# A change to a kernel

A Trainium2 kernel in raw Bass. Each change is traced through the code before it is run; then its result is given, and at the end why.

## The inputs

The reference program's inputs, by name, type and shape:

~~~text
L0_attn_x: float32 [8, 256, 256]
L0_attn_w_qkv: float32 [768, 256]
L0_attn_w_lr: float32 [6, 256]
L0_attn_w_o: float32 [256, 256]
L0_attn_w0: float32 [2, 128, 128]
L0_attn_w1: float32 [2, 128, 128]
L0_attn_w2: float32 [2, 128, 128]
L0_attn_o_norm_w: float32 [128]
L0_ffn_gate_w: float32 [16, 256]
L0_ffn_w13: float32 [16, 352, 256]
L0_ffn_w2: float32 [16, 256, 176]
L0_ffn_sw13: float32 [704, 256]
L0_ffn_sw2: float32 [256, 352]
L0_c: float32 [8, 256]
L0_wmod: float32 [256, 1536]
~~~

## The kernel

This version passes the check below. Parts that the changes do not touch are left out, as marked.

~~~python
import math
import struct
from contextlib import ExitStack
import concourse.bass as bass
from concourse import mybir
F32 = mybir.dt.float32
F32R = mybir.dt.float32r
BF16 = mybir.dt.bfloat16
ALU = mybir.AluOpType
ACT = mybir.ActivationFunctionType
AX = mybir.AxisListType
P = 128
B, L, D = 8, 256, 256
T = B * L
NT = T // P
TPB = L // P
BLK = 512
NBLK = T // BLK
KC = D // P
NH, HD = 2, 128
QKV = 3 * D
NLR = 3 * NH
NMAT = B * NH * 3
# ... lines 24 to 29 left out
CPG = 5
# ... lines 31 to 34 left out
LN_EPS = 1e-5
L2_EPS = 1e-5
BASE_LR = 0.01
BASE_LR_INV = BASE_LR + math.log(-math.expm1(-BASE_LR))
NS_COEFFS = [(4.0848, -6.8946, 2.927), (3.9505, -6.3029, 2.6377), (3.7418, -5.5913, 2.3037),
             (2.8769, -3.1427, 1.2046), (2.8366, -3.0525, 1.2012)]
NS_STEPS = len(NS_COEFFS)
SA, CA, GA, SB_, CB, GB = range(6)
# ... lines 43 to 47 left out
NS = [tuple(as_bf16(v) for v in abc) for abc in NS_COEFFS]
def build(nc, x_d, c_d, wmod_d, qkvw_d, w02_d, w1_d, wnat_d, wo_d, onw_d, gate_d, sel_d, ident_d, moew_d, out_d):
    ctx = ExitStack()
    with ctx:
# ... lines 52 to 61 left out
        def sb(name, shape, dt):
            n = 1
            for s in shape[1:]:
                n *= s
            return at(name, shape, dt, region(n * (2 if dt == BF16 else 4)))
        K16 = T * 2 * 4
# ... lines 68 to 71 left out
        R_qT = region(K16)
        R_kT = region(K16)
        R_vT = region(K16)
        R_dw = region(NMAT * P * 4)
        R_x1T = R_kT + NMAT * P * 4
        R_tmp = region(32768)
# ... lines 78 to 80 left out
        qk = at("qk", [P, 2 * NH, NT, P], F32, R_q)
        v = at("v", [P, NH, NT, P], F32, R_v)
        qT = at("qT", [P, NH, T], F32, R_qT)
        kT = at("kT", [P, NH, T], F32, R_kT)
        vT = at("vT", [P, NH, T], F32, R_vT)
        h1T = at("h1T", [P, KC, T], F32, R_dw)
        dw = at("dw", [P, NMAT, P], F32, R_dw)
        X = at("X", [P, NMAT, P], BF16, R_q)
        WT = at("WT", [P, NMAT, P], F32, R_kT)
        h2T = at("h2T", [P, KC, T], F32, R_qT)
        x1T = at("x1T", [P, KC, T], F32, R_x1T)
        h2hi = at("h2hi", [P, KC, T], F32R, R_x1T + K16)
        assert R_x1T + 2 * K16 == R_dw + NMAT * P * 4
        h2lo = at("h2lo", [P, KC, T], F32R, R_q)
        wog = at("wog", [P, B, NH, D], F32, R_wo)
        whi = [at("whi0", [P, CPG, WCOLS], F32R, R_k), at("whi1", [P, CPG, WCOLS], F32R, R_wo)]
        wlo = [at("wlo0", [P, CPG, WCOLS], F32R, R_v), at("wlo1", [P, CPG, WCOLS], F32R, R_x)]
        def carve(start, names):
            made, where = [], start
            for name, shape, dt in names:
                n = 2 if dt == BF16 else 4
                for s in shape[1:]:
                    n *= s
# ... lines 104 to 117 stand in the diff
        s_sb, hid, dhb, dgb, kl0, kl2, vl1 = ([tb[i], tb[7 + i]] for i in range(7))
        sg, u = tb[14], tb[15]
        (XT, Ar, Br), end = carve(R_tmp, [
            ("XT", [P, NMAT, P], BF16), ("Ar", [P, 2, BLK], BF16), ("Br", [P, 2, BLK], BF16)])
        assert end <= R_wo
        (g_sb, gh, osq, oT), end = carve(R_tmp, [
            ("g_sb", [P, 2, NH, L], F32), ("gh", [P, 2, NH, L], F32), ("osq", [P, 2, NH, L], F32), ("oT", [P, 2, NH, L], F32)])
        assert end <= R_tmp + 20480
        (ex, pe, top8, rep, msk, cmb, r1, r2, c3), end = carve(R_tmp, [
# ... lines 127 to 129 left out
        (sgm, am, pm, ahi, alo), end = carve(R_kT, [
            ("sgm", [P, 2, BLK], F32), ("am", [P, 2, BLK], F32), ("pm", [P, 3, BLK], F32)] + [
            ("ahi", [P, 3, BLK], F32R), ("alo", [P, 2, BLK], F32R)])
        assert end <= R_x1T
        (raw,), end = carve(R_tmp + 20480, [("raw", [P, 2, WCOLS], F32)])
        assert end <= R_wo
        ident = sb("ident", [P, P], F32)
        identb = sb("identb", [P, P], BF16)
        aI = sb("aI", [P, NS_STEPS, P], BF16)
# ... lines 139 to 145 left out
        scT = sb("scT", [P, KC, B], F32)
        modc = sb("modc", [P, 6, KC, B], F32)
        gab = sb("gab", [P, KC, B], F32)
        gsg = sb("gsg", [P, KC, B], F32)
        onw = sb("onw", [P, 1], F32)
# ... lines 151 to 161 stand in the diff
        lrs = sb("lrs", [P, NT, NLR], F32)
        lrq = sb("lrq", [P, NT, NLR], F32)
        lrp = sb("lrp", [P, NT, NLR], F32)
        lr = sb("lr", [P, NT, NLR], F32)
        fss = sb("fss", [P, NMAT], F32)
        fnb = sb("fnb", [P, NMAT], BF16)
        finv = sb("finv", [P, NMAT], F32)
# ... lines 169 to 175 stand in the diff
        oss = sb("oss", [P, NT * NH], F32)
        rr = sb("rr", [P, NT * NH], F32)
        mx = sb("mx", [P, NT], F32)
        sm = sb("sm", [P, NT], F32)
        junk = sb("junk", [P, P], F32)
        banks = [ctx.enter_context(nc.psum_tensor(f"ps{i}", [P, 2 * BLK], F32)) for i in range(4)]
# ... lines 182 to 191 stand in the diff
            "f_ps", "f_sd", "f_b", "f_inv", "x_init", "t_ps", "t_sb", "a_ps", "a_sb", "b_ps", "b_sb", "x_ps", "x_sb",
            "w_ok", "wt_ps", "wt_sb", "rss_ok", "ws_chain", "w_scale",
            "gh_ps", "g_ok", "gh_ok", "o_ps", "o_ok", "osq_ok", "oss_ps", "oss_v", "rr_ok", "y_ps", "x1a", "x1_ok",
            "x1t_ps", "x1t_ok", "stat2", "agg2", "var2", "rs2_ok", "xn2_ok", "tr2_ps", "h2_ok", "hi_ok", "lo_ok",
            "lg_ps", "rt", "rt_ex", "c3_ok", "c3_ps", "c3T_ok",
            "w_hi", "w_prep", "e_up", "e_sg", "e_a", "e_p", "e_hi", "e_lo", "e_dn", "y_acc")}
        block = ctx.enter_context(nc.Block())
        def bc(ap, n):
            return ap.to_broadcast(list(ap.shape[:-1]) + [n])
# ... lines 201 to 207 left out
            return bank(4 + i).rearrange("p (m d) -> p m d", d=P)
        def xt_ps(m):
            return bank(6 + m % 2).bitcast(BF16)[:, 0:BLK].rearrange("p (a d) -> p a d", d=P)
        def c3_ps(blk):
            return bank(4 + blk % 2).bitcast(BF16)[0:SPLITS * CROWS, 0:BLK]
# ... lines 213 to 220 stand in the diff
            sp.dma_start(sel[:, :, :], sel_d).then_inc(S["ld_sel"], 16)
            sp.wait_ge(S["dw_ps"], B)
            for j in range(CH):
                if j >= 2:
                    sp.wait_ge(S["w_prep"], j - 1)
                sp.dma_start(raw[:, j % 2, :], moew_d[:, j, :]).then_inc(S[f"ld_raw{j % 2}"], 16)
            for i in range(NBLK):
                sp.wait_ge(S["y_acc"], 2 * KC * ((NWG - 1) * NBLK + i + 1))
                sp.dma_start(out_d[:, :, i * BLK:(i + 1) * BLK], x1T[:, :, i * BLK:(i + 1) * BLK]).then_inc(S["st_out"], 16)
            sp.wait_ge(S["st_out"], 16 * NBLK)
        @block.gpsimd
        def _(po):
# ... lines 233 to 242 stand in the diff
                i, t = b % 2, b * TPB
                if b >= 2:
                    po.wait_ge(S["dw_ps"], b - 1)
                for h in range(NH):
                    for dst, j in ((kl0, 0), (kl2, 2)):
                        out = dst[i][:, :, :].rearrange("p (t h) d -> p t h d", h=NH)[:, :, h, :]
                        po.tensor_tensor(out, qk[:, NH + h, t:t + TPB, :], bc(lr[:, t:t + TPB, 3 * h + j:3 * h + j + 1], P),
                                         ALU.mult).then_inc(S["b_kl"], 1)
                po.wait_ge(S["b_u"], b + 1)
                po.tensor_tensor(u[:, :, :], s_sb[i][:, :, :], u[:, :, :], ALU.subtract).then_inc(S["b_ds"], 1)
            def split_weights(j):
                wg, c = divmod(j, CPG)
                if c == 0:
                    if wg == 0:
                        po.wait_ge(S["x_init"], NGRP)
                        po.wait_ge(S["dw_ps"], B)
                    elif wg == 1:
                        po.wait_ge(S["y_ps"], NT)
                        po.wait_ge(S["tr2_ps"], B)
                    else:
                        po.wait_ge(S["e_dn"], (wg - 1) * NBLK * CPG)
                po.wait_ge(S[f"ld_raw{j % 2}"], 16 * (j // 2 + 1))
                po.tensor_copy(whi[wg % 2][:, c, :], raw[:, j % 2, :]).then_inc(S["w_hi"], 1)
                po.wait_ge(S["w_hi"], j + 1)
                po.tensor_tensor(wlo[wg % 2][:, c, :], raw[:, j % 2, :], whi[wg % 2][:, c, :].bitcast(F32),
                                 ALU.subtract).then_inc(S["w_prep"], 1)
            for j in range(CPG):
                split_weights(j)
            for g in range(NGRP):
                po.wait_ge(S["x_sb"], NGRP * (NS_STEPS - 1) + g + 1)
                wv = dw[:, g * MPG:(g + 1) * MPG, :]
                po.tensor_tensor(wv, wv, X[:, g * MPG:(g + 1) * MPG, :], ALU.add).then_inc(S["w_ok"], 1)
# ... lines 275 to 289 stand in the diff
                b = s - 1
                if b >= 0:
                    po.wait_ge(S["oss_v"], b + 1)
                    po.tensor_tensor(rr[:, 4 * b:4 * b + 4], oss[:, 4 * b:4 * b + 4], mhalf[:, :], ALU.pow).then_inc(S["rr_ok"], 1)
                if s + 2 < B:
                    row_scales(s + 2)
                if b >= 0:
                    t = TPB * b
                    po.wait_ge(S["var2"], b + 1)
                    po.tensor_tensor(rstd[:, t:t + TPB], var2[:, t:t + TPB], mhalf[:, 0:TPB], ALU.pow).then_inc(S["rs2_ok"], 1)
            for j in range(CPG, CH):
# ... lines 301 to 345 stand in the diff
                    m = b * 6 + h * 3
                    if h == 0:
                        ac.wait_ge(S["dw_ps"], b + 1)
                    ac.activation(dw[:, m:m + 3, :], bank(6 + h)[:, 0:3 * P].rearrange("p (a d) -> p a d", d=P),
                                  ACT.Copy).then_inc(S["dw_sb"], 1)
            def grad_squares(b):
                ac.wait_ge(S["xb_ok"], b + 1)
                for m in range(b * 6, b * 6 + 6):
                    if m:
                        ac.wait_ge(S["f_ss"], m)
                    ac.activation(junk[:, :], X[:, m, :], ACT.Square, bias=zero[:, :], accum_out=fss[:, m:m + 1]).then_inc(S["f_ss"], 1)
            for b in range(B):
# ... lines 358 to 361 left out
                ac.activation(s_sb[i][:, :, :], gate_ps(i), ACT.Sigmoid, bias=zero[:, :]).then_inc(S["sig"], 1)
# ... lines 363 to 376 left out
            ac.activation(fnb[:, :], bank(0)[:, 0:NMAT], ACT.Sqrt, bias=zero[:, :]).then_inc(S["f_sd"], 1)
            for g in range(NGRP):
                ac.wait_ge(S["t_ps"], g + 1)
                ac.activation(XT[:, g * MPG:(g + 1) * MPG, :], xt_ps(g), ACT.Copy).then_inc(S["t_sb"], 1)
            for r in range(NGRP * NS_STEPS + 2):
                n = r
                if n < NGRP * NS_STEPS:
# ... lines 384 to 386 left out
                    ac.activation(Ar[:, n % 2, :], bank(n % 2), ACT.Copy, scale=NS[n // NGRP][1]).then_inc(S["a_sb"], 1)
                n = r - 2
                if n >= 0:
                    g = n % NGRP
                    ac.wait_ge(S["x_ps"], n + 1)
                    ac.activation(X[:, g * MPG:(g + 1) * MPG, :], bank(4 + n % 2).rearrange("p (a d) -> p a d", d=P),
                                  ACT.Copy).then_inc(S["x_sb"], 1)
            def row_squares(b):
                ac.wait_ge(S["w_ok"], (6 * b + 5) // MPG + 1)
                for m in range(6 * b, 6 * b + 6):
                    if m:
                        ac.wait_ge(S["rss_ok"], m)
                    ac.activation(junk[:, :], dw[:, m, :], ACT.Square, bias=zero[:, :], accum_out=rows[:, m:m + 1]).then_inc(S["rss_ok"], 1)
            row_squares(0)
            row_squares(1)
            for s in range(B + 3):
                b = s - 1
                if 0 <= b < B:
# ... lines 405 to 407 left out
                    ac.activation(osq[:, b % 2, :, :], oT[:, b % 2, :, :], ACT.Square, bias=zero[:, :]).then_inc(S["osq_ok"], 1)
                b = s
                if b < B:
                    ac.wait_ge(S["gh_ps"], b + 1)
                    ac.wait_ge(S["w_scale"], b + 1)
                    if b >= 2:
                        ac.wait_ge(S["gh_ok"], NH * (b - 1))
                    for h in range(NH):
                        ac.activation(g_sb[:, b % 2, h, :], bank(2)[:, h * L:(h + 1) * L], ACT.Silu,
                                      scale=wsc[:, b, 3 * h:3 * h + 1], bias=zero[:, :]).then_inc(S["g_ok"], 1)
                b = s - 3
                if b >= 0:
# ... lines 420 to 425 stand in the diff
                    ac.wait_ge(S["h2_ok"], KC * (b + 1))
                    ac.activation(h2hi[:, :, tok], h2T[:, :, tok], ACT.Copy).then_inc(S["hi_ok"], 1)
                for b in (2 * s + 2, 2 * s + 3):
                    if b < B:
                        row_squares(b)
                b = s - 2
                if 0 <= b < B:
                    ac.wait_ge(S["x1t_ps"], b + 1)
                    ac.wait_ge(S["rss_ok"], NMAT)
                    ac.activation(x1T[:, :, b * L:(b + 1) * L], bank(6).rearrange("p (c t) -> p c t", c=KC), ACT.Copy).then_inc(S["x1t_ok"], 1)
            ac.wait_ge(S["rt"], 2)
            ac.activation(ex[:, :, :], ex[:, :, :], ACT.Exp, bias=zero[:, :]).then_inc(S["rt_ex"], 1)
            for blk in range(NBLK):
                ac.wait_ge(S["c3_ps"], blk + 1)
                ac.activation(c3T[:, blk * BLK:(blk + 1) * BLK], c3_ps(blk), ACT.Copy).then_inc(S["c3T_ok"], 1)
            NU = NWG * NBLK * CPG
            def high(n):
# ... lines 443 to 445 left out
                ac.activation(ahi[:, n % 3, :], pm[:, n % 3, :], ACT.Copy).then_inc(S["e_hi"], 1)
            for n in range(NU):
# ... lines 448 to 450 left out
                ac.activation(sgm[:, n % 2, :], bank(n % 2), ACT.Silu, bias=zero[:, :]).then_inc(S["e_sg"], 1)
                if n >= 1:
                    high(n - 1)
            high(NU - 1)
# ... lines 455 to 515 stand in the diff
                pe_.wait_ge(S["b_dg"], b + 1)
                pe_.wait_ge(S["b_kl"], 4 * (b + 1))
                pe_.wait_ge(S["b_vl"], 4 * (b + 1))
                if b >= 1:
                    pe_.wait_ge(S["dw_sb"], NH * b)
                for h in range(NH):
                    for j, (left, right) in enumerate(((dgb, kl0), (vl1, hid), (dhb, kl2))):
                        for tl in range(TPB):
                            last = mm(bank(6 + h)[:, j * P:(j + 1) * P], left[i][:, tl * NH + h, :], right[i][:, tl * NH + h, :],
                                      start=(tl == 0), stop=(tl == TPB - 1))
                last.then_inc(S["dw_ps"], 1)
            for b in range(B):
                i = b % 2
                if b < 2:
                    pe_.wait_ge(S["at_sb_v"], NBLK * NH)
                    pe_.wait_ge(S["at_sb_a"], 2 * NBLK * NH)
# ... lines 532 to 544 left out
            mm(bank(0)[:, 0:NMAT], ones[:, :], fss[:, :], start=True, stop=True).then_inc(S["f_ps"], 1)
# ... lines 546 to 673 left out
            def down(n):
                wg, blk, c = n // (NBLK * CPG), n // CPG % NBLK, n % CPG
# ... lines 676 to 684 left out
            def up(n):
                wg, blk, c = n // (NBLK * CPG), n // CPG % NBLK, n % CPG
# ... lines 687 to 689 left out
                if wg == 0 and c == 0:
                    pe_.wait_ge(S["lo_ok"], BLK // L * (blk + 1))
# ... lines 692 to 700 left out
            def combine(n):
                wg, blk, c = n // (NBLK * CPG), n // CPG % NBLK, n % CPG
                mm(bank(4 + n % 2), sel[:, wg * CPG + c, :], c3T[:, blk * BLK:(blk + 1) * BLK], start=True, stop=True).then_inc(S["e_up"], 1)
# ... lines 704 to 706 left out
            for blk in range(NBLK):
                if blk >= 2:
                    pe_.wait_ge(S["c3T_ok"], blk - 1)
                for i in range(4):
                    last = pe_.transpose(c3_ps(blk)[:, i * P:(i + 1) * P], c3[:, blk * 4 + i, :], identb[:, :])
                last.then_inc(S["c3_ps"], 1)
            pe_.wait_ge(S["c3T_ok"], NBLK)
            pe_.wait_ge(S["ld_sel"], 16)
# ... lines 715 to 722 left out
        def _(ve):
            ve.memset(zero[:, :], 0.0).then_inc(S["const"], 1)
            ve.memset(eps[:, :], LN_EPS).then_inc(S["const"], 1)
            ve.memset(ones[:, :], 1.0).then_inc(S["const"], 1)
# ... lines 727 to 749 stand in the diff
                ve.wait_ge(done, base + 2)
# ... lines 751 to 797 stand in the diff
                nonlocal n_c
                n_c += 1
                ins.then_inc(S["lr_c"], 1)
                ve.wait_ge(S["lr_c"], n_c)
            step(ve.tensor_scalar(lrp[:, :, :], lra[:, :, :], 2.0, None, ALU.add))
            step(ve.reciprocal(lrp[:, :, :], lrp[:, :, :]))
            step(ve.tensor_tensor(lrs[:, :, :], lra[:, :, :], lrp[:, :, :], ALU.mult))
            step(ve.tensor_tensor(lrq[:, :, :], lrs[:, :, :], lrs[:, :, :], ALU.mult))
            step(ve.tensor_scalar(lrp[:, :, :], lrq[:, :, :], 1.0 / 15, None, ALU.mult))
            for k in (13, 11, 9, 7, 5, 3):
                step(ve.scalar_tensor_tensor(out=lrp[:, :, :], in0=lrp[:, :, :], scalar=1.0 / k, in1=lrq[:, :, :], op0=ALU.add, op1=ALU.mult))
# ... lines 809 to 818 stand in the diff
            for b in range(B):
                i = b % 2
                ve.wait_ge(S["sig"], b + 1)
                if b >= 2:
# ... lines 823 to 825 left out
                ve.tensor_tensor(sg[:, :, :], s_sb[i][:, :, :], gate_ps(i), ALU.mult).then_inc(S["b_sg"], 1)
                ve.wait_ge(S["b_sg"], b + 1)
                ve.scalar_tensor_tensor(out=u[:, :, :], in0=s_sb[i][:, :, :], scalar=-1.0, in1=sg[:, :, :], op0=ALU.add, op1=ALU.mult).then_inc(S["b_u"], 1)
                ve.tensor_tensor(hid[i][:, :, :], sg[:, :, :], hid_ps(i), ALU.mult).then_inc(S["b_hid"], 1)
                ve.tensor_tensor(dhb[i][:, :, :], sg[:, :, :], dh_ps(i), ALU.mult).then_inc(S["b_dhb"], 1)
                ve.wait_ge(S["b_ds"], b + 1)
                ve.tensor_tensor(dgb[i][:, :, :], u[:, :, :], hid_ps(i), ALU.mult).then_inc(S["b_t"], 1)
                ve.wait_ge(S["b_t"], b + 1)
                ve.tensor_tensor(dgb[i][:, :, :], dgb[i][:, :, :], dh_ps(i), ALU.mult).then_inc(S["b_dg"], 1)
# ... lines 835 to 838 left out
            ve.tensor_scalar(fnb[:, :], fnb[:, :], 1e-7, None, ALU.add).then_inc(S["f_b"], 1)
            ve.wait_ge(S["f_b"], 1)
            ve.reciprocal(finv[:, :], fnb[:, :]).then_inc(S["f_inv"], 1)
            ve.wait_ge(S["f_inv"], 1)
            for g in range(NGRP):
                Xg = X[:, g * MPG:(g + 1) * MPG, :]
                ve.tensor_tensor(Xg, Xg, bc(finv[:, g * MPG:(g + 1) * MPG].rearrange("p (a o) -> p a o", o=1), P), ALU.mult).then_inc(S["x_init"], 1)
            NR = NGRP * NS_STEPS
            for r in range(NR + 5):
                n = r - 1
                if 0 <= n < NR:
# ... lines 850 to 853 left out
                    ve.scalar_tensor_tensor(out=Br[:, n % 2, :], in0=bank(2 + n % 2), scalar=c_ / (b_ * b_), in1=Ar[:, n % 2, :],
                                            op0=ALU.mult, op1=ALU.add).then_inc(S["b_sb"], 1)
# ... lines 856 to 865 left out
            for s in range(B + 3):
                b = s - 1
                if 0 <= b < B:
# ... lines 869 to 871 left out
                    for h in range(NH):
                        ve.tensor_scalar(oT[:, b % 2, h, :], bank(4)[:, h * L:(h + 1) * L], wsc[:, b, 3 * h + 1:3 * h + 2],
                                         None, ALU.mult).then_inc(S["o_ok"], 1)
                b = s
                if b < B:
                    ve.wait_ge(S["w_scale"], b + 1)
                    if b >= 2:
                        ve.wait_ge(S["o_ps"], b - 1)
                    for h in range(NH):
                        ve.wait_ge(S["g_ok"], NH * b + h + 1)
                        ve.scalar_tensor_tensor(out=gh[:, b % 2, h, :], in0=bank(3)[:, h * L:(h + 1) * L], scalar=wsc[:, b, 3 * h + 2:3 * h + 3],
                                                in1=g_sb[:, b % 2, h, :], op0=ALU.mult, op1=ALU.mult).then_inc(S["gh_ok"], 1)
                b = s - 1
                if 0 <= b < B:
                    cols = slice(4 * b, 4 * b + 4)
                    ve.wait_ge(S["oss_ps"], b + 1)
                    ve.tensor_scalar(oss[:, cols], bank(7)[:, cols], 1.0 / HD, LN_EPS, ALU.mult, ALU.add).then_inc(S["oss_v"], 1)
                b = s - 2
                if 0 <= b < B:
                    ve.wait_ge(S["rs2_ok"], b + 1)
                    ve.wait_ge(S["x1t_ps"], b + 1)
                    for t in range(b * TPB, (b + 1) * TPB):
                        ve.tensor_scalar(x[:, t, :], x[:, t, :], mv[:, t, 0:1], rstd[:, t:t + 1], ALU.subtract, ALU.mult).then_inc(S["xn2_ok"], 1)
                b = s - 1
                if 0 <= b < B:
                    ve.wait_ge(S["rr_ok"], b + 1)
                    tiles = range(b * TPB, (b + 1) * TPB)
                    for h, done in enumerate(("x1a", "x1_ok")):
                        for t in tiles:
                            ve.wait_ge(S["y_ps"] if h == 0 else S["x1a"], t + 1)
                            ve.scalar_tensor_tensor(out=x[:, t, :], in0=bank(5 * (t % TPB))[:, h * D:(h + 1) * D], scalar=rr[:, t * NH + h:t * NH + h + 1],
                                                    in1=x[:, t, :], op0=ALU.mult, op1=ALU.add).then_inc(S[done], 1)
                    for t in tiles:
                        ve.wait_ge(S["x1_ok"], t + 1)
                        ve.bn_stats(st[:, t, :], x[:, t, :]).then_inc(S["stat2"], 1)
# ... lines 907 to 910 left out
                    ve.tensor_scalar(var2[:, b * TPB:(b + 1) * TPB], mv[:, b * TPB:(b + 1) * TPB, 1], LN_EPS, None, ALU.add).then_inc(S["var2"], 1)
# ... lines 912 to 959 left out
            def add_y(q):
                blk = q % NBLK
# ... lines 962 to 983 left out
def kernel(**inputs):
# ... lines 985 to 991 left out
    wnat = np.stack([m[h] for h in range(NH) for m in (w0, w1, w2)], 1)
# ... lines 993 to 1027 left out
~~~

## The check

Each version is built for the chip and then run in the instruction-level simulator with its race detector on. The run must end, and the outputs must be finite and agree with the reference within bounds. A version can fail by a data race, a semaphore race, a deadlock, NaN or inf, wrong values, a read of memory that it has not written, or a refusal by the build. The simulator fills memory that was never written with NaN and refuses most reads of bytes that still belong to an earlier tile. The race detector takes semaphore waits and drains, with what follows from them, as order. Queue order serves between TensorE's matmuls and transposes, except in the row-tile case below; on another engine it does not order a compute instruction's write after an earlier compute instruction's read, whatever the distance. It also counts as data races, when nothing orders them, two engines on one PSUM bank and 32-partition quadrant, reads included; two matmuls from different row tiles of one tiling mode into one bank and quadrant; and two Pool instructions in which different Q7 cores both read or both write the same 16 partitions, the cores being counted from each operand's start partition. A wait on an engine's compute instruction covers its earlier compute instructions. Most reads of SBUF or PSUM bytes last written under another tensor's name are refused, padding included.

## Change 1, to the kernel above

~~~diff
--- before.py
+++ after.py
@@ -104,14 +104,12 @@
                 made.append(at(name, shape, dt, where))
                 where += (n + 31) // 32 * 32
             return made, where
-        (wmod, xn, sq, ohot, garow, gaab, gasg), end = carve(R_tmp, [
+        (wmod, xn, sq, ohot, garow, gaab, gasg, woT, wnat), end = carve(R_tmp, [
             ("wmod", [P, KC, 6 * D], F32), ("xn", [P, 4, D], F32), ("sq", [P, 2, BLK], F32), ("ohot", [B, B, P], F32),
-            ("garow", [B, D], F32), ("gaab", [B, D], F32), ("gasg", [B, D], F32)])
+            ("garow", [B, D], F32), ("gaab", [B, D], F32), ("gasg", [B, D], F32), ("woT", [P, NH, D], F32), ("wnat", [P, 6, P], F32)])
         assert end <= R_wo
-        (qkvw,), end = carve(R_qT, [("qkvw", [P, KC, QKV + NLR], F32)])
-        assert end <= R_kT
-        (woT, wnat), end = carve(end, [("woT", [P, NH, D], F32), ("wnat", [P, 6, P], F32)])
-        assert end <= R_kT
+        (qkvw,), end = carve(R_dw + K16, [("qkvw", [P, KC, QKV + NLR], F32)])
+        assert end <= R_tmp
         names = [(f"{n}{i}", [P, 4, P], F32) for i in range(2) for n in ("s_", "hid", "dhb", "dgb", "kl0", "kl2", "vl1")]
         tb, end = carve(R_tmp, names + [("sg", [P, 4, P], F32), ("u", [P, 4, P], F32)])
         assert end <= R_wo
@@ -151,11 +149,13 @@
         eps = sb("eps", [P, 1], F32)
         zero = sb("zero", [P, 1], F32)
         wss = sb("wss", [P, 6], F32)
+        wnorm = sb("wnorm", [P, 6], F32)
         st = sb("st", [P, NT, 6], F32)
         mv = sb("mv", [P, NT, 2], F32)
         rstd = sb("rstd", [P, NT], F32)
         var2 = sb("var2", [P, NT], F32)
         ss = sb("ss", [P, 2 * NH, NT], F32)
+        qkn = sb("qkn", [P, 2 * NH, NT], F32)
         rn = sb("rn", [P, 2 * NH, NT], F32)
         lrz = sb("lrz", [P, NT, NLR], F32)
         lra = sb("lra", [P, NT, NLR], F32)
@@ -169,7 +169,7 @@
         rows = sb("rows", [P, NMAT], F32)
         rowsn = sb("rowsn", [P, NMAT], F32)
         rowsi = sb("rowsi", [P, NMAT], F32)
-        half = sb("half", [P, 6], F32)
+        half = sb("half", [P, 16], F32)
         mhalf = sb("mhalf", [P, 4], F32)
         mone = sb("mone", [P, 6], F32)
         wsc = sb("wsc", [P, B, 6], F32)
@@ -182,10 +182,10 @@
         def bank(i):
             return banks[i // 2][:, (i % 2) * BLK:(i % 2 + 1) * BLK]
         S = {n: sem(n) for n in (
-            "ld_x0", "ld_x1", "ld_mod", "ld_qkv", "ld_c", "ld_wn", "ld_w", "ld_sel", "ld_raw0", "ld_raw1", "st_out",
-            "const", "silu_c", "mod_ps", "mod_sb", "mod_ok", "ohot_ok", "ga_ps", "ga_sb", "ga_ok", "gb_ps", "gb_done", "wn_ss",
-            "stat1", "stat", "sd", "rs_ok", "xn_ok", "tr_ps", "h1_ok",
-            "qkv_ps", "qk_sb", "v_sb", "sq_ok", "ss_ok", "nrm", "nrm_ok", "sc_k", "sc_q", "at_ps", "at_sb_a", "at_sb_v",
+            "ld_xa", "ld_xb", "ld_xc", "ld_mod", "ld_mod2", "ld_id", "ld_qkv", "ld_c", "ld_wn", "ld_w", "ld_sel", "ld_raw0", "ld_raw1", "st_out",
+            "const", "silu_c", "mod_ps", "mod_sb", "mod_ok", "ohot_ok", "ga_ps", "ga_sb", "ga_ok", "wo_ok", "gb_ps", "gb_done", "wn_ss", "wn_ok",
+            "stat1", "agg1", "var1", "rs_ok", "xn_ok", "tr_ps", "h1_ok",
+            "qkv_ps", "qk_sb", "v_sb", "sq_ok", "ss_ok", "nrm", "nrm_e", "nrm_ok", "sc_k", "sc_q", "at_ps", "at_sb_a", "at_sb_v",
             "lr_z", "lr_e", "lr_c", "lr_ok",
             "up_ps", "sig", "b_sg", "b_u", "b_ds", "b_dhb", "b_hid", "b_t", "b_dg", "b_kl", "b_vl", "dw_ps", "dw_sb",
             "xb_ok", "f_ss",
@@ -213,8 +213,9 @@
         @block.sync
         def _(sp):
             sp.dma_start(cT[:, :, :], c_d).then_inc(S["ld_c"], 16)
-            sp.dma_start(wmod[:, :, :], wmod_d).then_inc(S["ld_mod"], 16)
-            sp.dma_start(x[:, NT // 2:, :], x_d[:, NT // 2:, :]).then_inc(S["ld_x1"], 16)
+            sp.dma_start(x[:, 0:4, :], x_d[:, 0:4, :]).then_inc(S["ld_xa"], 16)
+            sp.dma_start(x[:, 4:8, :], x_d[:, 4:8, :]).then_inc(S["ld_xb"], 16)
+            sp.dma_start(x[:, 8:, :], x_d[:, 8:, :]).then_inc(S["ld_xc"], 16)
             sp.dma_start(w02[:, :, :], w02_d).then_inc(S["ld_w"], 16)
             sp.dma_start(w1s[:, :, :], w1_d).then_inc(S["ld_w"], 16)
             sp.dma_start(gatew[:, :, :], gate_d).then_inc(S["ld_w"], 16)
@@ -233,10 +234,24 @@
             po.dma_start(wnat[:, :, :], wnat_d).then_inc(S["ld_wn"], 16)
             po.dma_start(woT[:, :, :], wo_d).then_inc(S["ld_wn"], 16)
             po.dma_start(onw[:, :], onw_d).then_inc(S["ld_wn"], 16)
-            po.wait_ge(S["nrm_ok"], 1)
-            for t in range(NT):
-                q_t = qk[:, 0:NH, t, :]
-                po.tensor_tensor(q_t, q_t, bc(rn[:, 0:NH, t:t + 1], P), ALU.mult).then_inc(S["sc_q"], 1)
+            po.wait_ge(S["const"], 6)
+            def inverse_deviation(blk):
+                po.wait_ge(S["var1"], blk + 1)
+                po.tensor_tensor(rstd[:, blk * 4:blk * 4 + 4], var2[:, blk * 4:blk * 4 + 4], mhalf[:, :], ALU.pow).then_inc(S["rs_ok"], 1)
+            for blk in range(NBLK - 1):
+                inverse_deviation(blk)
+            po.wait_ge(S["wn_ss"], 6)
+            po.tensor_tensor(wnorm[:, :], wss[:, :], half[:, 0:6], ALU.pow).then_inc(S["wn_ok"], 1)
+            for blk in range(NBLK):
+                tiles = slice(blk * 4, blk * 4 + 4)
+                po.wait_ge(S["ss_ok"], 4 * (blk + 1))
+                po.tensor_tensor(qkn[:, :, tiles], ss[:, :, tiles], half[:, :].rearrange("p (a t) -> p a t", a=2 * NH), ALU.pow).then_inc(S["nrm"], 1)
+                po.wait_ge(S["nrm_ok"], blk + 1)
+                for t in range(blk * 4, blk * 4 + 4):
+                    q_t = qk[:, 0:NH, t, :]
+                    po.tensor_tensor(q_t, q_t, bc(rn[:, 0:NH, t:t + 1], P), ALU.mult).then_inc(S["sc_q"], 1)
+                if blk == 0:
+                    inverse_deviation(NBLK - 1)
             po.wait_ge(S["lr_ok"], 1)
             po.wait_ge(S["sc_k"], NT)
             for b in range(B):
@@ -275,15 +290,14 @@
             def row_scales(b):
                 m = slice(6 * b, 6 * b + 6)
                 po.wait_ge(S["rss_ok"], 6 * (b + 1))
-                po.tensor_tensor(rowsn[:, m], rows[:, m], half[:, :], ALU.pow).then_inc(S["ws_chain"], 1)
+                po.tensor_tensor(rowsn[:, m], rows[:, m], half[:, 0:6], ALU.pow).then_inc(S["ws_chain"], 1)
                 po.wait_ge(S["ws_chain"], 3 * b + 1)
                 po.tensor_scalar(rowsi[:, m], rowsn[:, m], L2_EPS, None, ALU.add).then_inc(S["ws_chain"], 1)
                 po.wait_ge(S["ws_chain"], 3 * b + 2)
                 po.tensor_tensor(rowsn[:, m], rowsi[:, m], mone[:, :], ALU.pow).then_inc(S["ws_chain"], 1)
                 po.wait_ge(S["ws_chain"], 3 * b + 3)
-                po.tensor_tensor(wsc[:, b, :], rowsn[:, m], wss[:, :], ALU.mult).then_inc(S["w_scale"], 1)
-            po.wait_ge(S["const"], 6)
-            po.wait_ge(S["wn_ss"], 7)
+                po.tensor_tensor(wsc[:, b, :], rowsn[:, m], wnorm[:, :], ALU.mult).then_inc(S["w_scale"], 1)
+            po.wait_ge(S["wn_ok"], 1)
             row_scales(0)
             row_scales(1)
             for s in range(B + 1):
@@ -301,45 +315,50 @@
                 split_weights(j)
         @block.scalar
         def _(ac):
-            ac.dma_start(x[:, 0:NT // 2, :], x_d[:, 0:NT // 2, :]).then_inc(S["ld_x0"], 16)
-            ac.dma_start(ident[:, :], ident_d).then_inc(S["ld_qkv"], 16)
+            ac.dma_start(wmod[:, :, 0:2 * D], wmod_d[:, :, 0:2 * D]).then_inc(S["ld_mod"], 16)
+            ac.dma_start(ident[:, :], ident_d).then_inc(S["ld_id"], 16)
             ac.dma_start(qkvw[:, :, :], qkvw_d).then_inc(S["ld_qkv"], 16)
+            ac.dma_start(wmod[:, :, 2 * D:], wmod_d[:, :, 2 * D:]).then_inc(S["ld_mod2"], 16)
             ac.wait_ge(S["const"], 3)
             ac.wait_ge(S["ld_c"], 16)
             ac.activation(scT[:, :, :], cT[:, :, :], ACT.Silu, bias=zero[:, :]).then_inc(S["silu_c"], 1)
-            ac.wait_ge(S["ld_wn"], 48)
-            for m in range(6):
-                if m:
-                    ac.wait_ge(S["wn_ss"], m)
-                ac.activation(junk[:, :], wnat[:, m, :], ACT.Square, bias=zero[:, :], accum_out=wss[:, m:m + 1]).then_inc(S["wn_ss"], 1)
-            ac.wait_ge(S["wn_ss"], 6)
-            ac.activation(wss[:, :], wss[:, :], ACT.Sqrt, bias=zero[:, :]).then_inc(S["wn_ss"], 1)
-            ac.wait_ge(S["stat"], NT)
-            ac.activation(rstd[:, :], mv[:, :, 1], ACT.Sqrt, bias=eps[:, :]).then_inc(S["sd"], 1)
-            ac.wait_ge(S["mod_ok"], 1)
-            for n in range(NBLK * KC):
-                blk, c = divmod(n, KC)
+            def h1_out(blk, c):
+                n = blk * KC + c
                 ac.wait_ge(S["tr_ps"], n + 1)
                 for i in range(BLK // L):
                     b = blk * (BLK // L) + i
-                    ac.activation(h1T[:, c, b * L:(b + 1) * L], bank(n % 4)[:, i * L:(i + 1) * L], ACT.Identity,
+                    ac.activation(h1T[:, c, b * L:(b + 1) * L], bank(n % 2)[:, i * L:(i + 1) * L], ACT.Identity,
                                   scale=modc[:, CA, c, b:b + 1], bias=modc[:, SA, c, b:b + 1]).then_inc(S["h1_ok"], 1)
-            for t in range(NT):
-                ac.wait_ge(S["qkv_ps"], t + 1)
-                ac.activation(qk[:, :, t, :], bank(4 + t % 2).rearrange("p (a d) -> p a d", d=P), ACT.Silu,
-                              bias=zero[:, :]).then_inc(S["qk_sb"], 1)
-                ac.activation(v[:, :, t, :], bank(6 + t % 2)[:, 0:NH * HD].rearrange("p (a d) -> p a d", d=P), ACT.Silu,
-                              bias=zero[:, :]).then_inc(S["v_sb"], 1)
-                ac.activation(lrz[:, t, :], bank(6 + t % 2)[:, NH * HD:NH * HD + NLR], ACT.Copy).then_inc(S["v_sb"], 1)
-            ac.wait_ge(S["ss_ok"], NT)
-            ac.activation(rn[:, :, :], ss[:, :, :], ACT.Sqrt, bias=zero[:, :]).then_inc(S["nrm"], 1)
+            def turned_out(blk, kind):
+                for h in range(NH):
+                    n = blk * 6 + kind * NH + h
+                    ac.wait_ge(S["at_ps"], n + 1)
+                    dst = (vT, kT)[kind]
+                    ac.activation(dst[:, h, blk * BLK:(blk + 1) * BLK], bank(2 + n % 2), ACT.Copy).then_inc(S["at_sb_a"], 1)
+            ac.wait_ge(S["mod_ok"], 1)
+            for c in range(KC):
+                h1_out(0, c)
+            for t in range(NT + 5):
+                blk, i = divmod(t, 4)
+                if t < NT:
+                    ac.wait_ge(S["qkv_ps"], t + 1)
+                    ac.activation(qk[:, :, t, :], bank(4 + t % 2).rearrange("p (a d) -> p a d", d=P), ACT.Silu,
+                                  bias=zero[:, :]).then_inc(S["qk_sb"], 1)
+                    ac.activation(v[:, :, t, :], bank(6 + t % 2)[:, 0:NH * HD].rearrange("p (a d) -> p a d", d=P), ACT.Silu,
+                                  bias=zero[:, :]).then_inc(S["v_sb"], 1)
+                    ac.activation(lrz[:, t, :], bank(6 + t % 2)[:, NH * HD:NH * HD + NLR], ACT.Copy).then_inc(S["v_sb"], 1)
+                if i in (1, 2) and blk + 1 < NBLK:
+                    h1_out(blk + 1, i - 1)
+                if i in (2, 3) and blk >= 1:
+                    turned_out(blk - 1, i - 2)
+                if t == 3:
+                    ac.wait_ge(S["ld_wn"], 48)
+                    for m in range(6):
+                        if m:
+                            ac.wait_ge(S["wn_ss"], m)
+                        ac.activation(junk[:, :], wnat[:, m, :], ACT.Square, bias=zero[:, :], accum_out=wss[:, m:m + 1]).then_inc(S["wn_ss"], 1)
             ac.wait_ge(S["lr_z"], 2)
             ac.activation(lra[:, :, :], lra[:, :, :], ACT.Exp, scale=-1.0, bias=zero[:, :]).then_inc(S["lr_e"], 1)
-            for n in range(2 * NBLK * NH):
-                kind, blk, h = n // (NBLK * NH), n // NH % NBLK, n % NH
-                ac.wait_ge(S["at_ps"], n + 1)
-                dst = vT if kind == 0 else kT
-                ac.activation(dst[:, h, blk * BLK:(blk + 1) * BLK], bank(n % 4), ACT.Copy).then_inc(S["at_sb_a"], 1)
             ac.wait_ge(S["lr_ok"], 1)
             def grads_out(b):
                 for h in range(NH):
@@ -420,6 +439,7 @@
                     tok = slice(b * L, (b + 1) * L)
                     ac.wait_ge(S["tr2_ps"], b + 1)
                     ac.wait_ge(S["wt_ps"], NGRP)
+                    ac.wait_ge(S["mod_sb"], 7)
                     for c in range(KC):
                         ac.activation(h2T[:, c, tok], bank(1)[:, c * L:(c + 1) * L], ACT.Identity,
                                       scale=modc[:, CB, c, b:b + 1], bias=modc[:, SB_, c, b:b + 1]).then_inc(S["h2_ok"], 1)
@@ -455,61 +475,80 @@
         @block.tensor
         def _(pe_):
             mm = pe_.matmul
-            pe_.wait_ge(S["silu_c"], 1)
-            pe_.wait_ge(S["ld_mod"], 16)
-            for j in range(6):
-                for c in range(KC):
-                    for kc in range(KC):
-                        last = mm(bank(4)[:, (j * KC + c) * B:(j * KC + c + 1) * B],
-                                  wmod[:, kc, j * D + c * P:j * D + (c + 1) * P], scT[:, kc, :], start=(kc == 0), stop=(kc == KC - 1))
-            last.then_inc(S["mod_ps"], 1)
-            for kc in range(KC):
-                last = mm(bank(5)[0:B, 0:D], scT[:, kc, :], wmod[:, kc, GA * D:(GA + 1) * D], start=(kc == 0), stop=(kc == KC - 1))
-            last.then_inc(S["ga_ps"], 1)
-            pe_.wait_ge(S["ld_qkv"], 32)
-            for n in range(NBLK * KC):
-                blk, c = divmod(n, KC)
+            def modulation(js):
+                for j in js:
+                    for c in range(KC):
+                        for kc in range(KC):
+                            last = mm(bank(3)[:, (j * KC + c) * B:(j * KC + c + 1) * B],
+                                      wmod[:, kc, j * D + c * P:j * D + (c + 1) * P], scT[:, kc, :], start=(kc == 0), stop=(kc == KC - 1))
+                last.then_inc(S["mod_ps"], 1)
+            def xn_turned(blk, c):
+                n = blk * KC + c
                 pe_.wait_ge(S["xn_ok"], 4 * (blk + 1))
-                if n >= 4:
-                    pe_.wait_ge(S["h1_ok"], 2 * (n - 3))
+                if n >= 2:
+                    pe_.wait_ge(S["h1_ok"], 2 * (n - 1))
                 for i in range(4):
-                    last = pe_.transpose(bank(n % 4)[:, i * P:(i + 1) * P], xn[:, i, c * P:(c + 1) * P], ident[:, :])
+                    last = pe_.transpose(bank(n % 2)[:, i * P:(i + 1) * P], xn[:, i, c * P:(c + 1) * P], ident[:, :])
                 last.then_inc(S["tr_ps"], 1)
-            pe_.wait_ge(S["ga_ok"], 4)
-            pe_.wait_ge(S["ohot_ok"], 1)
-            for b in range(B):
+            def gate_spread(b):
+                pe_.wait_ge(S["ga_ok"], 4)
+                pe_.wait_ge(S["ohot_ok"], 1)
                 if b < 2:
-                    pe_.wait_ge(S["mod_sb"], 1)
+                    pe_.wait_ge(S["mod_sb"], 3)
                 else:
                     pe_.wait_ge(S["gb_done"], b - 1)
-                mm(bank(4 + b % 2)[:, 0:D], ohot[:, b, :], garow[:, :], start=True, stop=True).then_inc(S["gb_ps"], 1)
-            for t in range(NT):
-                if t < 2:
-                    pe_.wait_ge(S["gb_done"], B)
-                else:
-                    pe_.wait_ge(S["v_sb"], 2 * (t - 1))
-                pe_.wait_ge(S["h1_ok"], 4 * (t // 4 + 1))
-                for o, n0, n1 in ((bank(4 + t % 2), 0, BLK), (bank(6 + t % 2), BLK, QKV + NLR)):
-                    for c in range(KC):
-                        last = mm(o[:, 0:n1 - n0], h1T[:, c, t * P:(t + 1) * P], qkvw[:, c, n0:n1], start=(c == 0), stop=(c == KC - 1))
-                last.then_inc(S["qkv_ps"], 1)
-            for n in range(3 * NBLK * NH):
-                kind, blk, h = n // (NBLK * NH), n // NH % NBLK, n % NH
+                mm(bank(2 + b % 2)[:, 0:D], ohot[:, b, :], garow[:, :], start=True, stop=True).then_inc(S["gb_ps"], 1)
+            def turned(blk, kind):
                 if kind == 0:
                     pe_.wait_ge(S["v_sb"], 2 * 4 * (blk + 1))
                 else:
                     pe_.wait_ge(S["sc_k"] if kind == 1 else S["sc_q"], 4 * (blk + 1))
-                if n < 4:
-                    pe_.wait_ge(S["h1_ok"], 2 * NBLK * KC)
-                elif n - 4 < 2 * NBLK * NH:
-                    pe_.wait_ge(S["at_sb_a"], n - 3)
-                else:
-                    pe_.wait_ge(S["at_sb_v"], n - 3 - 2 * NBLK * NH)
-                for i in range(4):
-                    t = blk * 4 + i
-                    src = v[:, h, t, :] if kind == 0 else qk[:, (NH if kind == 1 else 0) + h, t, :]
-                    last = pe_.transpose(bank(n % 4)[:, i * P:(i + 1) * P], src, ident[:, :])
-                last.then_inc(S["at_ps"], 1)
+                for h in range(NH):
+                    n = blk * 6 + kind * NH + h
+                    if kind == 0 and blk == 0:
+                        pe_.wait_ge(S["gb_done"], B)
+                    elif kind == 0:
+                        pe_.wait_ge(S["at_sb_v"], NH * (blk - 1) + h + 1)
+                    else:
+                        pe_.wait_ge(S["at_sb_a"], 2 * NH * blk + NH * (kind - 1) + h + 1)
+                    for i in range(4):
+                        t = blk * 4 + i
+                        src = v[:, h, t, :] if kind == 0 else qk[:, (NH if kind == 1 else 0) + h, t, :]
+                        last = pe_.transpose(bank(2 + n % 2)[:, i * P:(i + 1) * P], src, ident[:, :])
+                    last.then_inc(S["at_ps"], 1)
+            pe_.wait_ge(S["silu_c"], 1)
+            pe_.wait_ge(S["ld_mod"], 16)
+            modulation((SA, CA))
+            pe_.wait_ge(S["ld_id"], 16)
+            for c in range(KC):
+                xn_turned(0, c)
+            pe_.wait_ge(S["ld_qkv"], 16)
+            for t in range(NT + 5):
+                blk, i = divmod(t, 4)
+                if t < NT:
+                    if t >= 2:
+                        pe_.wait_ge(S["v_sb"], 2 * (t - 1))
+                    pe_.wait_ge(S["h1_ok"], 4 * (blk + 1))
+                    for o, n0, n1 in ((bank(4 + t % 2), 0, BLK), (bank(6 + t % 2), BLK, QKV + NLR)):
+                        for c in range(KC):
+                            last = mm(o[:, 0:n1 - n0], h1T[:, c, t * P:(t + 1) * P], qkvw[:, c, n0:n1], start=(c == 0), stop=(c == KC - 1))
+                    last.then_inc(S["qkv_ps"], 1)
+                if t == 0:
+                    pe_.wait_ge(S["ld_mod2"], 16)
+                    pe_.wait_ge(S["mod_sb"], 1)
+                    modulation((SB_, CB, GB))
+                    for kc in range(KC):
+                        last = mm(bank(2)[0:B, 0:D], scT[:, kc, :], wmod[:, kc, GA * D:(GA + 1) * D], start=(kc == 0), stop=(kc == KC - 1))
+                    last.then_inc(S["ga_ps"], 1)
+                if 2 <= t < 6:
+                    gate_spread(2 * (t - 2))
+                    gate_spread(2 * (t - 2) + 1)
+                if i in (1, 2) and blk + 1 < NBLK:
+                    xn_turned(blk + 1, i - 1)
+                if i in (2, 3) and blk >= 1:
+                    turned(blk - 1, i - 2)
+                if i == 0 and blk >= 2:
+                    turned(blk - 2, 2)
             pe_.wait_ge(S["ld_w"], 48)
             def grads(b):
                 i = b % 2
@@ -727,23 +766,20 @@
             ve.memset(half[:, :], 0.5).then_inc(S["const"], 1)
             ve.memset(mhalf[:, :], -0.5).then_inc(S["const"], 1)
             ve.memset(mone[:, :], -1.0).then_inc(S["const"], 1)
-            ve.wait_ge(S["ld_qkv"], 32)
-            ve.tensor_copy(identb[:, :], ident[:, :]).then_inc(S["const"], 1)
-            for k in range(NS_STEPS):
-                ve.tensor_scalar(aI[:, k, :], ident[:, :], NS[k][0], None, ALU.mult).then_inc(S["const"], 1)
-            ve.tensor_copy(ohot[:, :, :], bc(ident[0:B, 0:B].rearrange("p (b o) -> p b o", o=1), P)).then_inc(S["ohot_ok"], 1)
-            for t in range(NT):
-                if t % 8 == 0:
-                    ve.wait_ge(S["ld_x0" if t == 0 else "ld_x1"], 16)
-                ve.bn_stats(st[:, t, :], x[:, t, :]).then_inc(S["stat1"], 1)
-            for t in range(NT):
-                ve.wait_ge(S["stat1"], t + 1)
-                ve.bn_aggr(mv[:, t, :], st[:, t, :]).then_inc(S["stat"], 1)
-            ve.wait_ge(S["mod_ps"], 1)
-            ve.tensor_copy(modc[:, :, :, :], bank(4)[:, 0:6 * KC * B].rearrange("p (j c b) -> p j c b", j=6, c=KC)).then_inc(S["mod_sb"], 1)
-            ve.wait_ge(S["mod_sb"], 1)
-            for j in (CA, CB):
-                ve.tensor_scalar(modc[:, j, :, :], modc[:, j, :, :], 1.0, None, ALU.add).then_inc(S["mod_sb"], 1)
+            def stats(blk):
+                for t in range(blk * 4, blk * 4 + 4):
+                    ve.bn_stats(st[:, t, :], x[:, t, :]).then_inc(S["stat1"], 1)
+                for t in range(blk * 4, blk * 4 + 4):
+                    ve.wait_ge(S["stat1"], t + 1)
+                    ve.bn_aggr(mv[:, t, :], st[:, t, :]).then_inc(S["agg1"], 1)
+                ve.wait_ge(S["agg1"], 4 * (blk + 1))
+                ve.tensor_scalar(var2[:, blk * 4:blk * 4 + 4], mv[:, blk * 4:blk * 4 + 4, 1], LN_EPS, None, ALU.add).then_inc(S["var1"], 1)
+            def normalise(blk):
+                ve.wait_ge(S["rs_ok"], blk + 1)
+                if blk >= 1:
+                    ve.wait_ge(S["tr_ps"], KC * blk)
+                for t in range(blk * 4, blk * 4 + 4):
+                    ve.tensor_scalar(xn[:, t % 4, :], x[:, t, :], mv[:, t, 0:1], rstd[:, t:t + 1], ALU.subtract, ALU.mult).then_inc(S["xn_ok"], 1)
             def gate_of(dst, src, mag, sign, done, base):
                 ve.scalar_tensor_tensor(out=mag, in0=src, scalar=-1.0, in1=src, op0=ALU.mult, op1=ALU.max).then_inc(done, 1)
                 ve.tensor_scalar(sign, src, 0.0, 2.0, ALU.is_ge, ALU.mult).then_inc(done, 1)
@@ -751,47 +787,84 @@
                 ve.tensor_scalar(mag, mag, 0.25, None, ALU.max).then_inc(done, 1)
                 ve.wait_ge(done, base + 3)
                 ve.scalar_tensor_tensor(out=dst, in0=sign, scalar=-1.0, in1=mag, op0=ALU.add, op1=ALU.mult).then_inc(done, 1)
-            gate_of(modc[:, GB, :, :], modc[:, GB, :, :], gab[:, :, :], gsg[:, :, :], S["mod_sb"], 3)
-            ve.wait_ge(S["mod_sb"], 7)
-            ve.tensor_copy(gab[:, :, :], modc[:, GB, :, :]).then_inc(S["mod_ok"], 1)
-            ve.wait_ge(S["sd"], 1)
-            ve.reciprocal(rstd[:, :], rstd[:, :]).then_inc(S["rs_ok"], 1)
-            ve.wait_ge(S["rs_ok"], 1)
-            for t in range(NT):
-                if t >= 4:
-                    ve.wait_ge(S["tr_ps"], KC * (t // 4))
-                ve.tensor_scalar(xn[:, t % 4, :], x[:, t, :], mv[:, t, 0:1], rstd[:, t:t + 1], ALU.subtract, ALU.mult).then_inc(S["xn_ok"], 1)
-            ve.wait_ge(S["ga_ps"], 1)
-            ve.tensor_copy(garow[:, :], bank(5)[0:B, 0:D]).then_inc(S["ga_sb"], 1)
-            ve.wait_ge(S["ga_sb"], 1)
-            gate_of(garow[:, :], garow[:, :], gaab[:, :], gasg[:, :], S["ga_ok"], 0)
-            ve.wait_ge(S["ld_wn"], 48)
-            ve.tensor_scalar(woT[:, :, :], woT[:, :, :], onw[:, 0:1], None, ALU.mult).then_inc(S["ga_sb"], 1)
-            ve.wait_ge(S["ga_sb"], 2)
-            for b in range(B):
+            def gate_rows(b):
                 ve.wait_ge(S["gb_ps"], b + 1)
                 for h in range(NH):
-                    last = ve.tensor_tensor(wog[:, b, h, :], bank(4 + b % 2)[:, 0:D], woT[:, h, :], ALU.mult)
+                    last = ve.tensor_tensor(wog[:, b, h, :], bank(2 + b % 2)[:, 0:D], woT[:, h, :], ALU.mult)
                 last.then_inc(S["gb_done"], 1)
+            def q_out(blk):
+                for h in range(NH):
+                    n = blk * 6 + 2 * NH + h
+                    ve.wait_ge(S["at_ps"], n + 1)
+                    ve.tensor_copy(qT[:, h, blk * BLK:(blk + 1) * BLK], bank(2 + n % 2)).then_inc(S["at_sb_v"], 1)
+            def scale_k(blk):
+                tiles = slice(blk * 4, blk * 4 + 4)
+                ve.wait_ge(S["nrm"], blk + 1)
+                ve.tensor_scalar(qkn[:, :, tiles], qkn[:, :, tiles], L2_EPS, None, ALU.add).then_inc(S["nrm_e"], 1)
+                ve.wait_ge(S["nrm_e"], blk + 1)
+                ve.reciprocal(rn[:, :, tiles], qkn[:, :, tiles]).then_inc(S["nrm_ok"], 1)
+                ve.wait_ge(S["nrm_ok"], blk + 1)
+                for t in range(blk * 4, blk * 4 + 4):
+                    k_t = qk[:, NH:2 * NH, t, :]
+                    ve.tensor_tensor(k_t, k_t, bc(rn[:, NH:2 * NH, t:t + 1], P), ALU.mult).then_inc(S["sc_k"], 1)
+            ve.wait_ge(S["ld_xa"], 16)
+            stats(0)
+            ve.wait_ge(S["mod_ps"], 1)
+            psum_mod = bank(3)[:, 0:6 * KC * B].rearrange("p (j c b) -> p j c b", j=6, c=KC)
+            ve.tensor_copy(modc[:, SA:CA + 1, :, :], psum_mod[:, SA:CA + 1, :, :]).then_inc(S["mod_sb"], 1)
+            ve.wait_ge(S["mod_sb"], 1)
+            ve.tensor_scalar(modc[:, CA, :, :], modc[:, CA, :, :], 1.0, None, ALU.add).then_inc(S["mod_ok"], 1)
+            normalise(0)
+            ve.wait_ge(S["ld_xb"], 16)
+            stats(1)
+            normalise(1)
+            ve.wait_ge(S["ld_xc"], 16)
+            stats(2)
             for t in range(NT):
+                blk, i = divmod(t, 4)
                 ve.wait_ge(S["qk_sb"], t + 1)
                 if t >= 2:
                     ve.wait_ge(S["ss_ok"], t - 1)
                 ve.tensor_tensor(sq[:, t % 2, :].rearrange("p (a d) -> p a d", d=P), qk[:, :, t, :], qk[:, :, t, :], ALU.mult).then_inc(S["sq_ok"], 1)
                 ve.wait_ge(S["sq_ok"], t + 1)
                 ve.tensor_reduce(ss[:, :, t], sq[:, t % 2, :].rearrange("p (a d) -> p a d", d=P), AX.X, ALU.add).then_inc(S["ss_ok"], 1)
+                if t == 0:
+                    ve.wait_ge(S["ld_id"], 16)
+                    ve.tensor_copy(ohot[:, :, :], bc(ident[0:B, 0:B].rearrange("p (b o) -> p b o", o=1), P)).then_inc(S["ohot_ok"], 1)
+                    ve.wait_ge(S["mod_ps"], 2)
+                    ve.tensor_copy(modc[:, SB_:GB + 1, :, :], psum_mod[:, SB_:GB + 1, :, :]).then_inc(S["mod_sb"], 1)
+                    ve.wait_ge(S["ga_ps"], 1)
+                    ve.tensor_copy(garow[:, :], bank(2)[0:B, 0:D]).then_inc(S["ga_sb"], 1)
+                    ve.wait_ge(S["mod_sb"], 2)
+                    ve.tensor_scalar(modc[:, CB, :, :], modc[:, CB, :, :], 1.0, None, ALU.add).then_inc(S["mod_sb"], 1)
+                    gate_of(modc[:, GB, :, :], modc[:, GB, :, :], gab[:, :, :], gsg[:, :, :], S["mod_sb"], 3)
+                    ve.wait_ge(S["ga_sb"], 1)
+                    gate_of(garow[:, :], garow[:, :], gaab[:, :], gasg[:, :], S["ga_ok"], 0)
+                if t == 1:
+                    ve.wait_ge(S["ld_wn"], 48)
+                    ve.tensor_scalar(woT[:, :, :], woT[:, :, :], onw[:, 0:1], None, ALU.mult).then_inc(S["wo_ok"], 1)
+                    ve.wait_ge(S["wo_ok"], 1)
+                if 2 <= t < 6:
+                    gate_rows(2 * (t - 2))
+                    gate_rows(2 * (t - 2) + 1)
+                if t == 6:
+                    stats(3)
+                if i == 3 and 1 <= blk + 1 < NBLK - 1:
+                    normalise(blk + 2)
+                if i == 0 and blk >= 1:
+                    scale_k(blk - 1)
+                if i == 0 and blk >= 2:
+                    q_out(blk - 2)
+                if t == 9:
+                    ve.tensor_copy(identb[:, :], ident[:, :]).then_inc(S["const"], 1)
+                    for k in range(NS_STEPS):
+                        ve.tensor_scalar(aI[:, k, :], ident[:, :], NS[k][0], None, ALU.mult).then_inc(S["const"], 1)
             ve.wait_ge(S["v_sb"], 2 * NT)
             ve.tensor_scalar(lrz[:, :, :], lrz[:, :, :], BASE_LR_INV, None, ALU.add).then_inc(S["lr_z"], 1)
             ve.wait_ge(S["lr_z"], 1)
             ve.scalar_tensor_tensor(out=lra[:, :, :], in0=lrz[:, :, :], scalar=-1.0, in1=lrz[:, :, :], op0=ALU.mult, op1=ALU.max).then_inc(S["lr_z"], 1)
-            ve.wait_ge(S["nrm"], 1)
-            ve.tensor_scalar(rn[:, :, :], rn[:, :, :], L2_EPS, None, ALU.add).then_inc(S["nrm"], 1)
-            ve.wait_ge(S["nrm"], 2)
-            ve.reciprocal(rn[:, :, :], rn[:, :, :]).then_inc(S["nrm_ok"], 1)
-            ve.wait_ge(S["nrm_ok"], 1)
-            for t in range(NT):
-                k_t = qk[:, NH:2 * NH, t, :]
-                ve.tensor_tensor(k_t, k_t, bc(rn[:, NH:2 * NH, t:t + 1], P), ALU.mult).then_inc(S["sc_k"], 1)
+            scale_k(NBLK - 1)
+            q_out(NBLK - 2)
             ve.wait_ge(S["lr_e"], 1)
             n_c = 0
             def step(ins):
@@ -809,10 +882,7 @@
             step(ve.scalar_tensor_tensor(out=lrp[:, :, :], in0=lrp[:, :, :], scalar=1.0, in1=lrs[:, :, :], op0=ALU.add, op1=ALU.mult))
             step(ve.tensor_scalar(lrz[:, :, :], lrz[:, :, :], 0.0, None, ALU.max))
             ve.scalar_tensor_tensor(out=lr[:, :, :], in0=lrp[:, :, :], scalar=2.0, in1=lrz[:, :, :], op0=ALU.mult, op1=ALU.add).then_inc(S["lr_ok"], 1)
-            for n in range(NBLK * NH):
-                blk, h = divmod(n, NH)
-                ve.wait_ge(S["at_ps"], 2 * NBLK * NH + n + 1)
-                ve.tensor_copy(qT[:, h, blk * BLK:(blk + 1) * BLK], bank(n % 4)).then_inc(S["at_sb_v"], 1)
+            q_out(NBLK - 1)
             def cast_grads(b):
                 ve.wait_ge(S["dw_sb"], NH * (b + 1))
                 ve.tensor_copy(X[:, b * 6:b * 6 + 6, :], dw[:, b * 6:b * 6 + 6, :]).then_inc(S["xb_ok"], 1)
~~~

### Trace

1. The diff, in order.
- Carve: `woT` and `wnat` join R_tmp, and `qkvw` moves to `R_dw + K16`.
- New `wnorm` and `qkn`; `half` grows from 6 to 16 columns.
- Semaphores: `ld_xa/xb/xc`, `ld_mod2`, `ld_id`, `wo_ok`, `wn_ok`, `agg1`, `var1`, `nrm_e` come in; `ld_x0/x1`, `stat`, `sd` go.
- sync: x is loaded in three parts; `wmod` leaves this queue.
- gpsimd: `inverse_deviation`, `wnorm`, and per-block norms and q scaling; `row_scales` uses `half[:, 0:6]` and `wnorm`.
- scalar: wmod load in two parts; `h1_out` (banks 0/1), `turned_out` (banks 2/3), and the wnat squares at t=3; a `mod_sb` 7 wait before h2.
- tensor: modulation in two parts (bank 3), ga in bank 2, gate spread and q/k/v transposes in banks 2/3, qkv in banks 4-7, one loop of 21 trips.
- vector: the same stages interleaved in one loop of 16 trips, with a tail.

2. Space. R_tmp: wmod 12288, xn 4096, sq 4096, ohot 4096, three rows of 1024, woT 2048, wnat 3072. The sum is 12288+12288+3072+2048+3072 = 32768, exactly the region of 32768, and the 16 tiles of `tb` (2048 each) already reach the same end. qkvw takes 2*774*4 = 6192, padded to 6208, behind h1T's 16384 in a region of 24576: 22592 fits. The new small tensors add about 350 bytes.

3. Does the new aliasing expose old readers? woT spans 27648..29696 (tb13, tb14) and wnat spans 29696..32768 (tb14, tb15). `sg` (tb14) is written by vector after `sig`, which scalar raises after its wnat squares. woT's last readers are the `gate_rows` products; PE waits `gb_done` B before turning v, and `sig` follows from PE's work. kl2[1] (tb12) covers garow and gaab; gpsimd writes it after `lr_ok`, and vector raised that after waiting on all `gb_ps`. dw over qkvw is written after `dw_ps`, which PE raises after all qkv matmuls. qT no longer shares bytes with qkvw, which is needed now that q_out(0) runs while qkv still proceeds. All ordered.

4. Loads. `ident` has `ld_id`, awaited by PE before the first transpose and by vector at t=0 before ohot; identb and aI at t=9 come later on vector. `stats(0)`, `(1)`, `(2)` follow `ld_xa`, `ld_xb`, `ld_xc`; `stats(3)` at t=6 needs only xc. `modulation((SA, CA))` reads wmod columns 0..511, which `ld_mod` brings; the second half and GA wait on `ld_mod2`. Each new single-DMA semaphore is awaited at 16.

5. Modulation counts. `mod_sb`: copy 1, second copy 2, CB 3, then gate_of with base 3 gives 4, 5, wait 5, 6, wait 6, 7. Scalar's wait of 7 is met. PE's second pass into bank 3 waits `mod_sb` 1, so vector has read bank 3. Its `start` clears written bits in the bank, but SA and CA columns are not accumulated or read again. gate_spread(0) into bank 2 waits `ga_ok` 4, after garow was copied; gate_spread(1) into bank 3 waits `mod_sb` 3, after the second copy. Later spreads wait `gb_done` b-1. Closed.

6. Does dropping `ve.tensor_copy(gab, modc GB)` matter? No printed line outside `gate_of` reads `gab`, where it is the magnitude scratch. Lines 912 to 983 of vector are left out, so a later reader cannot be excluded. The printed lines show the copy only as the carrier of `mod_ok`; the gate itself stays in `modc[:, GB]`.

7. First trips. Vector: stats(0) raises var1 to 1; gpsimd (const 6) raises rs_ok to 1; normalise(0) raises xn_ok to 4; PE turns block 0 into banks 0 and 1 without a bank wait; scalar raises h1_ok to 4; qkv(0) needs 4. normalise(1) needs tr_ps 2, already given. PE t=0 then does the second modulation, with no wait on vector's t=0. Vector t=0 waits qk_sb 1, mod_ps 2, ga_ps 1: no cycle. At PE t=1 xn_turned(1,0), n=2, waits h1_ok 2 and xn_ok 8: met.

8. Middle trips. PE t=3 gate_spread(2) waits gb_done 1, from vector t=2, which needs qk_sb 3 and gb_ps. normalise(2) at vector t=3 waits rs_ok 3 and tr_ps 4 (PE t=1, 2). gpsimd then waits wn_ss 6, from scalar t=3, which depends only on ld_wn and qkv 3. Vector t=4 scale_k(0) waits nrm 1: gpsimd needs ss_ok 4, present. gpsimd then scales q and waits var1 4, from vector t=6. Vector t=7 normalise(3) waits rs_ok 4 and tr_ps 6 (PE t=5, 6). No circle.

9. Transposes, n = 6*blk + 2*kind + h, bank 2 + n%2. Block 0 v (n=0,1) waits gb_done 8, vector t=5. k (n=2,3) waits at_sb_a 1, 2; q (n=4,5) waits 3, 4; the next v (n=6,7) waits at_sb_v 1, 2, from q_out(0) at vector t=8. Each wait names the previous user of that bank, whether scalar or vector, so no two engines share bank 2 or 3.

10. Last trips. PE t=16 turned(2,2) needs sc_q 12. t=18 turned(3,0) needs at_sb_v 5, 6: q_out(2) in vector's tail, which waits at_ps 17, 18 from t=16. t=19 needs sc_k 16: scale_k(3), before q_out(2); at_sb_a 13, 14 exist after turned_out(3,0). Scalar then does Exp on lr_z 2, vector passes lr_e, raises lr_ok, and q_out(3) waits at_ps 23, 24 from t=20, whose at_sb_a waits are 15, 16. Totals 16 and 8 match `2 * NBLK * NH` and `NBLK * NH` at the later PE wait.

11. Same-engine hazards. The Trainium skill's vector engine page warns that its DRAIN does not make a same-engine read after write safe. New chains have waits: agg1 before var2, nrm_e before reciprocal, nrm_ok before scaling k, wo_ok before gate_rows. sq reuse waits ss_ok t-1. scale_k overwrites k read by sq: nrm implies ss_ok, hence sq_ok. Is scalar's `junk` unguarded, with the wn_ss 6 wait gone from scalar? gpsimd waits wn_ss 6 before nrm, vector waits nrm before its second lr_z, and scalar waits lr_z 2 before the next junk write. Ordered. The second-pass writes of st, mv, var2 and rstd come far behind their awaited readers.

12. Operands. `half` rearranged is [P,4,4], like ss and qkn slices; `rstd` slices of 4 match `mhalf`. Pow on gpsimd stays in SBUF, and that engine gets no PSUM operand, which the Trainium skill's PSUM page forbids. qkn's writers are disjoint by block. wnorm replaces the in-place root, so no printed wait on wn_ss 7 is left.

13. Weighing. No printed line yields a cycle, a missing wait or a stale byte. The riskiest new access is the shared use of banks 2 and 3 by gate spread, scalar and vector drains; `pe_.wait_ge(S["at_sb_v"], NH * (blk - 1) + h + 1)` and its siblings close it. The residual doubt is a hidden reader of `gab`, which would show as wrong values, or of a dropped count. The forecast is a pass.

Verdict before the run: it passes the check (chance of passing: 80 in 100).

### Result

The version passed the check.

## Why change 1 passed

A near version deadlocked:

~~~text
DeadlockException: Deadlock detected!
simulate(): machine quiescent with 29 timeline(s) still parked — deadlock:
  core 0 I-1350: parked on SemWait { wait: SyncWait { sync_type: semaphore, id: 117, ant_name: Some("mod_sb"), wait_mode: sem_ge_imm, wait_value: Some(8), wait_reg: None }, receive_overhead_ns: 8 }
  core 0 I-188: parked on SemWait { wait: SyncWait { sync_type: semaphore, id: 216, ant_name: Some("w_prep"), wait_mode: sem_ge_imm, wait_value: Some(6), wait_reg: None }, receive_overhead_ns: 0 }
[cut]
~~~

From that version to this one:

~~~diff
--- before.py
+++ after.py
@@ -440,5 +440,5 @@
                     ac.wait_ge(S["tr2_ps"], b + 1)
                     ac.wait_ge(S["wt_ps"], NGRP)
-                    ac.wait_ge(S["mod_sb"], 8)
+                    ac.wait_ge(S["mod_sb"], 7)
                     for c in range(KC):
                         ac.activation(h2T[:, c, tok], bank(1)[:, c * L:(c + 1) * L], ACT.Identity,
~~~

The pass rests most delicately on the split modulation. `mod_ok` is now raised once the SA and CA columns of `modc` are ready. SB_ and CB arrive later, at vector trip t=0, and scalar's h2 activations get a wait of their own, `ac.wait_ge(S["mod_sb"], 7)`. By the printed lines the order would hold without it, since scalar has already waited for `lr_ok`, which vector raises after those instructions; the count must still be one that is reached.

The count comes from the code. The first copy gives 1 (the CA add increments `mod_ok`), the second copy 2, the CB add 3, and the four instructions of `gate_of` with base 3 give 4 to 7. All are on vector, so 7 orders scalar behind both columns it reads, and nothing raises it further.

The near version waited for 8. Its message shows I-1350 parked on `mod_sb` 8, the value of the differing line. I-188 on `w_prep` 6 is likely a consequence. sync's `j - 1` is 6 at j=7, gpsimd's first `CPG` splits give only 5, and its later splits come after the output loop, which stalls behind scalar.

The rule is from the code and the message: a semaphore wait above the total of its increments never ends. The other new sharing, banks 2 and 3, holds by `gb_done` B, then `at_sb_a` and `at_sb_v`, each naming the previous drain.

On a chip. No chip run of this version is shown, and a pass in the simulator leaves that open.

The trace in hindsight. The forecast was right. Step 5 decided it, counting `mod_sb` to 7 and matching it with scalar's wait; that is the line on which the near version stuck. Steps 7 to 10 recount correctly: `at_sb_a` waits up to 16, `at_sb_v` up to 6, `at_ps` 23 and 24 for the last `q_out`. One figure is off: step 2's "about 350 bytes" is 24 + 256 + 40 = 320 before padding. Its other sums, 32768 and 22592, hold. Step 6 left open whether a left-out line reads `gab`; the pass settles that no needed value was lost there in this check. Step 12's claim about `wn_ss` 7 rests on printed lines only.

To carry over. When a stage is split and one of its increments moves to another semaphore, recount every increment, helper calls included, and compare the total with each wait. Give consumers of the later half a wait that covers it.
